# Retimed ScalarE copies out of PSUM (block sums, feature sum, transposed x, projections, score row) within each row group's chunk loop

A Trainium2 kernel in raw Bass, reviewed for correctness before it was run.

## The reference

~~~python
import numpy as np
import jax
import jax.numpy as jnp
def _softmax(x, axis=-1):
    return jax.nn.softmax(x, axis=axis)
def _gelu(x):
    return jax.nn.gelu(x, approximate=True)
def _silu(x):
    return jax.nn.silu(x)
def _sigmoid(x):
    return jax.nn.sigmoid(x)
def _layernorm(x, axis=-1, eps=1e-05):
    m = jnp.mean(x, axis=axis, keepdims=True)
    v = jnp.var(x, axis=axis, keepdims=True)
    return (x - m) / jnp.sqrt(v + eps)
def _scatter_add(tgt, idx, src, axis=0):
    return tgt.at[idx].add(src)
def _segment_sum(src, seg, n):
    return jax.ops.segment_sum(src, seg, n)
kernel_name = 'mk_adj_resnorm_d4_adj_r2_af7c5c'
def setup_inputs(seed: int=0):
    np.random.seed(seed)
    _w = jnp.asarray
    def _rec_inputs():
        import jax
        import jax.numpy as jnp
        _gk = jax.random.key(seed)
        x = -0.006082 + 1.001 * jax.random.normal(jax.random.fold_in(_gk, 1), (4096, 64), jnp.float32)
        _w = (1.0 + jnp.arange(4096, dtype=jnp.float32)) ** (-0.5)
        _w = _w / _w.mean()
        _pij = jnp.clip(0.000976562 * _w[:, None] * _w[None, :], 0.0, 1.0)
        _a = jax.random.uniform(jax.random.fold_in(_gk, 2), (4096, 4096)) < _pij
        adj = _a.astype(jnp.int32)
        return (x, adj)
    x, adj = _rec_inputs()
    def _L0_gnn_setup():
        import jax, jax.numpy as jnp
        import numpy as np
        ALPHA = 0.2
        NEG_INF = -9000000000000000.0
        key = jax.random.key(seed)
        k1, k2, k3, k4 = jax.random.split(key, 4)
        N, F_IN, F_OUT = (512, 64, 64)
        h = jax.random.normal(k1, (N, F_IN), dtype=jnp.float32)
        adj = jax.random.randint(k2, (N, N), 0, 2, dtype=jnp.int32)
        lim_W = 1.414 * np.sqrt(6.0 / (F_IN + F_OUT))
        W = jax.random.uniform(k3, (F_IN, F_OUT), minval=-lim_W, maxval=lim_W, dtype=jnp.float32)
        lim_a = 1.414 * np.sqrt(6.0 / (2 * F_OUT + 1))
        a = jax.random.uniform(k4, (2 * F_OUT, 1), minval=-lim_a, maxval=lim_a, dtype=jnp.float32)
        return {'h': h, 'adj': adj, 'W': W, 'a': a}
    _L0_gnn_all = _L0_gnn_setup()
    _L0_gnn_in = {k: v for k, v in _L0_gnn_all.items() if k in ('W', 'a')}
    del _L0_gnn_all
    def _L1_gnn_setup():
        import jax, jax.numpy as jnp
        import numpy as np
        N = 4096
        F_IN = 64
        F_OUT = 64
        NEG_SLOPE = 0.01
        MASK_FILL = -1000000000000.0
        key = jax.random.key(seed)
        k1, k2, k3, k4 = jax.random.split(key, 4)
        x = jax.random.normal(k1, (N, F_IN), dtype=jnp.float32)
        adj_matrix = jax.random.randint(k2, (N, N), 0, 2, dtype=jnp.int32)
        W = jax.random.normal(k3, (F_IN, F_OUT), dtype=jnp.float32) * (1.0 / np.sqrt(F_IN))
        a = jax.random.normal(k4, (2 * F_IN, 1), dtype=jnp.float32) * (1.0 / np.sqrt(2 * F_IN))
        return {'x': x, 'adj_matrix': adj_matrix, 'W': W, 'a': a}
    _L1_gnn_all = _L1_gnn_setup()
    _L1_gnn_in = {k: v for k, v in _L1_gnn_all.items() if k in ('W', 'a')}
    del _L1_gnn_all
    def _L2_gnn_setup():
        import jax, jax.numpy as jnp
        import numpy as np
        N = 4096
        D = 64
        NEG_INF = -9000000000000000.0
        LEAKY_SLOPE = 0.01
        key = jax.random.key(seed)
        k1, k2, k3 = jax.random.split(key, 3)
        h = jax.random.normal(k1, (N, D), dtype=jnp.float32)
        adj = jax.random.randint(k2, (N, N), 0, 2, dtype=jnp.int32)
        bound = float(np.sqrt(6.0 / (2 * D + 1)))
        a = jax.random.uniform(k3, (2 * D, 1), dtype=jnp.float32, minval=-bound, maxval=bound)
        return {'h': h, 'adj': adj, 'a': a}
    _L2_gnn_all = _L2_gnn_setup()
    _L2_gnn_in = {k: v for k, v in _L2_gnn_all.items() if k in ('a',)}
    del _L2_gnn_all
    def _L3_gnn_setup():
        import jax, jax.numpy as jnp
        import numpy as np
        ALPHA = 0.2
        NEG_BIG = jnp.float32(-9000000000000000.0)
        key = jax.random.key(seed)
        k1, k2, k3, k4 = jax.random.split(key, 4)
        N, F_IN, F_OUT = (4096, 64, 64)
        inputs = jax.random.normal(k1, (N, F_IN), dtype=jnp.float32)
        adj = jax.random.randint(k2, (N, N), 0, 2, dtype=jnp.int32)
        gain = 1.414
        lim_w = gain * np.sqrt(6.0 / (F_IN + F_OUT))
        W = jax.random.uniform(k3, (F_IN, F_OUT), dtype=jnp.float32, minval=-lim_w, maxval=lim_w)
        lim_a = gain * np.sqrt(6.0 / (2 * F_OUT + 1))
        a = jax.random.uniform(k4, (2 * F_OUT, 1), dtype=jnp.float32, minval=-lim_a, maxval=lim_a)
        return {'inputs': inputs, 'adj': adj, 'W': W, 'a': a}
    _L3_gnn_all = _L3_gnn_setup()
    _L3_gnn_in = {k: v for k, v in _L3_gnn_all.items() if k in ('W', 'a')}
    del _L3_gnn_all
    return {'x': x, 'adj': adj, 'L0_gnn_W': _L0_gnn_in['W'], 'L0_gnn_a': _L0_gnn_in['a'], 'L1_gnn_W': _L1_gnn_in['W'], 'L1_gnn_a': _L1_gnn_in['a'], 'L2_gnn_a': _L2_gnn_in['a'], 'L3_gnn_W': _L3_gnn_in['W'], 'L3_gnn_a': _L3_gnn_in['a']}
def reference(x, adj, L0_gnn_W, L0_gnn_a, L1_gnn_W, L1_gnn_a, L2_gnn_a, L3_gnn_W, L3_gnn_a):
    import jax
    import jax.numpy as jnp
    def _L0_gnn_ref(h, adj, W, a):
        import jax, jax.numpy as jnp
        import numpy as np
        ALPHA = 0.2
        NEG_INF = -9000000000000000.0
        F_OUT = W.shape[1]
        Wh = h @ W
        a1, a2 = (a[:F_OUT, 0], a[F_OUT:, 0])
        e = (Wh @ a1)[:, None] + (Wh @ a2)[None, :]
        e = jax.nn.leaky_relu(e, negative_slope=ALPHA)
        scores = jnp.where(adj > 0, e, jnp.float32(NEG_INF))
        attention = jax.nn.softmax(scores, axis=1)
        h_prime = attention @ Wh
        return jax.nn.elu(h_prime)
    def _L1_gnn_ref(x, adj_matrix, W, a):
        import jax, jax.numpy as jnp
        import numpy as np
        N = 4096
        F_IN = 64
        F_OUT = 64
        NEG_SLOPE = 0.01
        MASK_FILL = -1000000000000.0
        h = x @ W
        a1 = a[:F_OUT, 0]
        a2 = a[F_OUT:, 0]
        f1 = h @ a1
        f2 = h @ a2
        e = jax.nn.leaky_relu(f1[:, None] + f2[None, :], NEG_SLOPE)
        e = jnp.where(adj_matrix > 0, e, MASK_FILL)
        attention = jax.nn.softmax(e, axis=1)
        h_prime = attention @ h
        return jax.nn.elu(h_prime)
    def _L2_gnn_ref(h, adj, a):
        import jax, jax.numpy as jnp
        import numpy as np
        N = 4096
        D = 64
        NEG_INF = -9000000000000000.0
        LEAKY_SLOPE = 0.01
        a1 = a[:D, 0]
        a2 = a[D:, 0]
        src = h @ a1
        dst = h @ a2
        e = src[:, None] + dst[None, :]
        e = jnp.where(e > 0, e, LEAKY_SLOPE * e)
        e = jnp.where(adj > 0, e, NEG_INF)
        attention = jax.nn.softmax(e, axis=1)
        h_prime = attention @ h
        return h_prime
    def _L3_gnn_ref(inputs, adj, W, a):
        import jax, jax.numpy as jnp
        import numpy as np
        ALPHA = 0.2
        NEG_BIG = jnp.float32(-9000000000000000.0)
        Wh = inputs @ W
        F_out = W.shape[1]
        a_src = a[:F_out, 0]
        a_dst = a[F_out:, 0]
        e = (Wh @ a_src)[:, None] + (Wh @ a_dst)[None, :]
        e = jnp.where(e > 0, e, ALPHA * e)
        scores = jnp.where(adj > 0, e, NEG_BIG)
        attention = jax.nn.softmax(scores, axis=1)
        h_prime = attention @ Wh
        return jax.nn.elu(h_prime)
    x = _layernorm(x + _L0_gnn_ref(x, adj, L0_gnn_W, L0_gnn_a), axis=-1)
    x = _layernorm(x + _L1_gnn_ref(x, adj, L1_gnn_W, L1_gnn_a), axis=-1)
    x = _layernorm(x + _L2_gnn_ref(x, adj, L2_gnn_a), axis=-1)
    x = _layernorm(x + _L3_gnn_ref(x, adj, L3_gnn_W, L3_gnn_a), axis=-1)
    return x
_drawn_inputs = setup_inputs
def setup_inputs(seed=0):
    import zlib
    import numpy as np
    out = dict(_drawn_inputs(seed))
    spreads = {}
    factors = {}
    for name, (base, spread) in spreads.items():
        noise = np.random.default_rng([zlib.crc32(name.encode()), seed]).standard_normal(out[name].shape)
        drawn = base * np.exp(spread * noise) if base else spread * noise
        out[name] = jnp.asarray(drawn.astype(out[name].dtype))
    for name, factor in factors.items():
        out[name] = (out[name] * factor).astype(out[name].dtype)
    return out
~~~

## The kernel before

This version passed the check below.

Parts that the change does not touch are left out, as marked.

~~~python
from contextlib import ExitStack
import concourse.bass as bass
from concourse import mybir
from concourse.alu_op_type import AluOpType as ALU
ACT = mybir.ActivationFunctionType
AX_X = mybir.AxisListType.X
F32 = mybir.dt.float32
F16 = mybir.dt.float16
FP8 = mybir.dt.float8e4
U8 = mybir.dt.uint8
U32 = mybir.dt.uint32
I32 = mybir.dt.int32
RMAX = bass.bass_isa.ReduceOp.max
P = 128
N = 4096
D = 64
L = 4
NB = N // P
G = 8
GB = NB // G
GN = N // G
SLOPES = (0.2, 0.01, 0.01, 0.2)
HAS_ELU = (1.0, 1.0, 0.0, 1.0)
EPS = 1e-5
EDGE = 2.0
EDGE_BYTE = 64.0
EDGE_WORD = 0x40404040
S_COL, D_COL, H_COL = 0, 1, 2
PW = H_COL + D
EPI = 12
CT = 2
NC = NB // CT
ERING = 4
TRING = 8
SRING = 3
AHEAD = 12
VT = 4
NV = NB // VT
EARLY = 24
XPARTS = 4
BANKS = 7
F = D + 1
UP = 128.0
LOW = 4096.0
MAX_RANGE = 18.0
MAX_ABOVE = 2.0
MAX_SQUARE = 4761.0
K = 2.0 ** 40
ACT_TILES_FIRST = (2, 2, 1, 2)
ACT_TILES = (1, 2, 1, 2)
SETUP_AT, COPY_AT = (1, 2, 3, 4, 6), (7, 9)
SPREAD_AT, SROW_AT = (9, 10, 11, 12), 13
EVACUATE_AT = 3
HSUM_AT, HCOPY_AT = 1, 3
RECIP_AT, EXP_AT, ELU_AT, VARIANCE_AT = 8, 11, 11, 13
VARIANCE_SOON = 12
DMAX_AT, V_AT = 8, 11
SPLIT_AT, LOWS_AT = (12, 13, 14, 15), (14, 15)
SHIFT_AT, LOW6_AT = 8, 12
LATE_AT = 13
class Bag:
    pass
def place(nc, ctx):
    m = Bag()
    def sb(name, shape, dt):
        return ctx.enter_context(nc.sbuf_tensor(name, shape, dt))
    m.mask = sb("mask", [P, G, NB, GN], FP8)
    m.x = sb("x", [P, NB, D], F32)
    m.stage = sb("stage", [P, SRING, CT, GN], I32)
    m.proj = sb("proj", [P, NB, PW + 1], F32)
    m.shared = sb("shared", [P, 2 * VT * F], F32)
    m.xT = m.shared[0:D, 0:GN]
    m.t2 = m.shared[:, 0:GB * D].rearrange("p (b n) -> p b n", b=GB)
    m.squared = m.t2
    m.vals = sb("vals", [P, NB * 4 * F], F16)
    m.srow = sb("srow", [P, 2, GN], F32)
    m.steps = sb("steps", [P, TRING, CT, GN], FP8)
    m.edges = sb("edges", [P, ERING, 2, CT, GN], FP8)
    m.nd = sb("nd", [P, GB, F], F32)
    m.sums = sb("sums", [P, 4, GB, F], F32)
    low = m.sums[:, 2:4, :, :].rearrange("p a b n -> p (a b n)")
    m.t0 = low[:, 0:GB * F].rearrange("p (b n) -> p b n", b=GB)
    m.t1 = low[:, GB * F:GB * (F + D)].rearrange("p (b n) -> p b n", b=GB)
    m.small = sb("small", [P, 8, GB], F32)
    m.halfneg = sb("halfneg", [P, GB], F32)
    m.ident = sb("ident", [P, P], F32)
    m.ones = sb("ones", [P, P], F32)
    m.wall = sb("wall", [D, L, PW], F32)
    m.par = sb("par", [P, L, 2], F32)
    m.wcur = sb("wcur", [D, PW], F32)
    m.pcur = sb("pcur", [P, 2], F32)
    m.hsum = sb("hsum", [P, F], F32)
    m.cols = sb("cols", [P, 9, NB], F32)
    m.stats = sb("stats", [P, 32], F32)
    m.bad = sb("bad", [P, 1], I32)
    m.ps = ctx.enter_context(nc.psum_tensor("ps", [P, 8, 512], F32))
    return m
def apart(eng, turn):
    if not isinstance(turn, int):
        eng.nop(nofuse=True)
def general(nc, m, x, out):
    with ExitStack() as ctx:
        def sem(name):
            return ctx.enter_context(nc.semaphore("g_" + name))
        x_loaded = sem("x_loaded")
        par_ready = sem("par_ready")
        xT_in_psum = sem("xT_in_psum")
        xT_ready = sem("xT_ready")
        proj_in_psum = sem("proj_in_psum")
        proj_ready = sem("proj_ready")
        hsum_in_psum = sem("hsum_in_psum")
        hsum_ready = sem("hsum_ready")
        dneg_ready = sem("dneg_ready")
        dmin_ready = sem("dmin_ready")
        dve_step = sem("dve_step")
        acc_step = sem("acc_step")
        accT_in_psum = sem("accT_in_psum")
        chain = sem("chain")
        rows_in_psum = sem("rows_in_psum")
        rows_ready = sem("rows_ready")
        low_ready = sem("low_ready")
        score_ready = sem("score_ready")
        exp_ready = sem("exp_ready")
        prob_ready = sem("prob_ready")
        prob_used = sem("prob_used")
        epi = epilogue_semaphores(sem)
        out_done = sem("out_done")
        f = m.vals[:].bitcast(F32)
        def region(k, n=1):
            return f[:, k * GN:(k + n) * GN]
        acc = region(0)
        rows = region(1, 2).rearrange("p (r i) -> p r i", r=2)
        score = region(3, 2).rearrange("p (r i) -> p r i", r=2)
        prob = region(5, 2).rearrange("p (r i) -> p r i", r=2)
        stage = m.stage[:].bitcast(F32).rearrange("p a t n -> p (a t) n")
        diag = stage[:, 0:2, :]
        cols = stage[:, 2, :]
        dshift = cols[:, 0:NB]
        dslope = cols[:, NB:2 * NB]
        dneg = cols[:, 2 * NB:3 * NB]
        dnegmax = cols[:, 3 * NB:3 * NB + 1]
        dmin_neg = cols[:, 3 * NB + 1:3 * NB + 2]
        mu, q, top, r1, r2, q2 = (cols[:, 4 * NB + GB * k:4 * NB + GB * (k + 1)] for k in range(6))
        mask8 = m.mask[:].bitcast(U8)
        slope = m.pcur[:, 0:1]
        scol = m.proj[:, :, S_COL]
        dcol = m.proj[:, :, D_COL]
        block = ctx.enter_context(nc.Block())
        @block.tensor
        def _(pe):
            bad = pe.value_load(m.bad[0:1, 0:1], min_val=0, max_val=1)
            with pe.If(bad > 0):
                with pe.Fori(0, L) as l:
                    pe.wait_ge(par_ready, l + 1)
                    apart(pe, l)
                    pe.wait_ge(epi.x_ready, l * G + 1)
                    apart(pe, l)
                    for c in range(G):
                        if c >= 1:
                            pe.wait_ge(xT_ready, l * G + c)
                            apart(pe, l)
                        for b in range(GB):
                            last = nc.tensor.transpose(m.ps[0:D, 0, b * P:(b + 1) * P], m.x[:, c * GB + b, :], m.ident[:])
                        last.then_inc(xT_in_psum, 1)
                        pe.wait_ge(xT_ready, l * G + c + 1)
                        apart(pe, l)
                        if c >= 1:
                            pe.wait_ge(proj_ready, l * G + c)
                            apart(pe, l)
                        for b in range(GB):
                            last = nc.tensor.matmul(m.ps[:, 1, b * PW:(b + 1) * PW], m.xT[:, b * P:(b + 1) * P], m.wcur[:],
                                                    start=b == 0, stop=b == GB - 1, skip_group_check=True)
                        last.then_inc(proj_in_psum, 1)
                    pe.wait_ge(proj_ready, l * G + G)
                    apart(pe, l)
                    for b in range(NB):
                        last = nc.tensor.matmul(m.ps[:, 2, 0:D + 1], m.ones[:], m.proj[:, b, H_COL:],
                                                start=b == 0, stop=b == NB - 1)
                    last.then_inc(hsum_in_psum, 1)
                    with pe.Fori(0, G) as g:
                        k = l * G + g
                        pe.wait_ge(acc_step, k * NB + NB)
                        apart(pe, k)
                        for b in range(GB):
                            last = nc.tensor.transpose(m.ps[:, 3, b * P:(b + 1) * P], acc[:, b * P:(b + 1) * P], m.ident[:])
                        last.then_inc(accT_in_psum, 1)
                        pe.wait_ge(chain, k * 7 + 7)
                        apart(pe, k)
                        for r in range(2):
# ... lines 190 to 444 left out
def fast(nc, m, x_in, adjT, ws, wTs, avecs, out):
    with ExitStack() as ctx:
        def sem(name):
            return ctx.enter_context(nc.semaphore("f_" + name))
# ... lines 449 to 498 left out
        ROW = 5
# ... lines 500 to 517 left out
        def values32(k, first):
            flat = m.sums[:] if first else m.stage[:].bitcast(F32)
            flat = flat.rearrange("p a b n -> p (a b n)")
            n = k % slots(first)
            return flat[:, n * VT * 2 * F:(n + 1) * VT * 2 * F].rearrange("p (t n) -> p t n", t=VT)
        def slots(first):
            return 2 if first else 4
        def dm_step(l, part):
            return 3 * l - 1 + part
# ... lines 527 to 531 left out
        def act_tiles(c, first):
            return ACT_TILES[c % 4] if not first else ACT_TILES_FIRST[c % 4]
        def dve_steps(l, g, c, first):
            def made(first, chunks):
                return sum(act_tiles(n, first) < CT for n in range(chunks))
            here = g * made(first, NC) + made(first, c + 1)
            return here if first else (l - 1) * (G * made(False, NC)) + (G * made(True, NC) + here)
        def d_column(g, last_layer):
            return dlast if g == G - 1 and not last_layer else dneg
        @block.sync
        def _(sp):
# ... lines 543 to 563 left out
        def _(pe):
            pe.wait_ge(w_loaded, 160)
            pe.wait_ge(ident_ready, 1)
            for l in range(L):
                wt = m.ident[0:D, 0:D] if l == 2 else wT[:, (0, 1, None, 2)[l], :]
                last = nc.tensor.matmul(m.ps[0:D, 0, 2 * l:2 * l + 2], wt, avec[:, l, :], start=True, stop=True,
                                        skip_group_check=True)
# ... lines 571 to 615 left out
            def spread_next(g, b):
                block_j = (g + 1) % G * GB + b
                done = spread(m.proj[:, block_j, S_COL:S_COL + 1], 7, b)
                if b == GB - 1:
                    done.then_inc(srow_in_psum, 1)
            def layer(l, first, last_layer):
                if first:
                    spread_dmax(l)
                for g in range(G):
                    set_up = not last_layer if g >= 2 else g == 0 and not first
                    j = l * G + g - 2
                    for c in range(NC):
# ... lines 628 to 635 left out
                        for t, b in tiles:
# ... lines 637 to 641 left out
                            elif t == 0 and not first:
                                pe.wait_ge(sums_read, l * NB - GB + block_i % GB + 1 if block_i < GB else l * NB)
                                apart(pe, l)
                            i = slice(b * P, (b + 1) * P)
# ... lines 646 to 652 left out
                        if c < NC - 1:
                            last.then_inc(edges_used, 1)
                        if g == 1 and c == HSUM_AT:
                            pe.wait_ge(hpart_step, l * G + G)
                            apart(pe, l)
# ... lines 658 to 665 left out
                            hs.then_inc(hsum_in_psum, 1)
                        if set_up and c in SETUP_AT:
                            if c == SETUP_AT[0]:
                                pe.wait_ge(srow_ready, l * G + g)
                                apart(pe, l)
                            if c == SETUP_AT[0] and g == 2:
                                pe.wait_ge(hsum_ready, l + 1)
                                apart(pe, l)
                            setup(j, (g - 2) % G, SETUP_AT.index(c), l if g >= 2 else l - 1)
                        if g == G - 1 and not last_layer and c == DMAX_AT:
                            spread_dmax(l + 1)
                        if c in SPREAD_AT and not (g == G - 1 and last_layer):
                            if c == SPREAD_AT[0]:
                                if not first or g >= 1:
                                    pe.wait_ge(srow_ready, l * G + g)
                                    apart(pe, l)
                                if set_up:
                                    pe.wait_ge(proj_ready, j + 1)
                                    apart(pe, j)
                                if g == 1:
                                    pe.wait_ge(hsum_ready, l + 1)
                                    apart(pe, l)
                                if g == G - 1 or first and g == 0:
                                    pe.wait_ge(shift_ready, l + 2 if g else 1)
                                    apart(pe, l)
                            spread_next(g, SPREAD_AT.index(c))
                        if g == 0 and not first and c == LATE_AT:
                            pe.wait_ge(srow_ready, l * G + 1)
                            apart(pe, l)
                            for step in range(GB + 1):
                                setup(l * G - 1, G - 1, step, l - 1)
            layers(pe, layer)
            pe.wait_ge(bad_ready, 1)
            nc.tensor.matmul(m.ps[:, 7, 0:1], m.ones[:], bad, start=True, stop=True).then_inc(bad_in_psum, 1)
        @block.scalar
        def _(act):
            def copy_proj(g, bank):
                return nc.scalar.copy(m.proj[:, g * GB:(g + 1) * GB, 0:PW],
                                      m.ps[:, bank, 0:GB * PW].rearrange("p (b n) -> p b n", b=GB))
            def squares(g):
                return nc.scalar.activation(m.squared, m.proj[:, g * GB:(g + 1) * GB, H_COL:PW], ACT.Square,
                                            accum_out=fsquare[:, g:g + 1])
            def steps(l, g, c, first, last_layer):
                n = (l * G + g) * NC + c
                if not first or n >= TRING:
                    act.wait_ge(edges_ready, n - TRING + 1)
                    apart(act, n)
                if c == 0 and first and g == 0:
                    act.wait_ge(i_srow_ready, 1)
                elif c == 0:
                    act.wait_ge(srow_ready, l * G + g)
                    apart(act, l)
                if first and g == 0 and c == 0:
                    act.wait_ge(dm_ready, 1)
                elif not first and g == 0 and c * CT in (0, EARLY, EARLY + GB):
                    act.wait_ge(dm_ready, dm_step(l, (0, EARLY, EARLY + GB).index(c * CT)))
                    apart(act, l)
                if g == G - 1 and not last_layer and c == 0:
                    act.wait_ge(dlast_ready, l + 1)
                    apart(act, l)
                for u in range(act_tiles(c, first)):
                    t = c * CT + u
                    last = nc.scalar.activation(m.steps[:, c % TRING, u, :], m.srow[:, g % 2, :], ACT.Relu, scale=-1.0,
                                                bias=d_column(g, last_layer)[:, t:t + 1], saturate=False)
                last.then_inc(step_act, 1)
            for g in range(0, G, 2):
                act.wait_ge(i_xT_in_psum, g + 1)
                nc.scalar.copy(xT_all[:, g * GN:(g + 1) * GN], m.ps[0:D, g, :]).then_inc(i_xT_ready[0], 1)
            for g in range(G):
                act.wait_ge(i_proj_in_psum, g + 1)
                copy_proj(g, g).then_inc(i_proj_ready, 1)
            for g in range(G):
                act.wait_ge(i_proj_ready, g + 1)
                if g >= 1:
                    act.wait_ge(square_ready, g)
                squares(g).then_inc(square_ready, 1)
            def make_v(l, part, first):
                t = slice(0, NB) if first else (slice(0, EARLY), slice(EARLY, EARLY + GB), slice(EARLY + GB, NB))[part]
                act.wait_ge(dm_ready, 1 if first else dm_step(l, part))
                apart(act, l)
                nc.scalar.activation(v[:, t], dm[:, t], ACT.Exp)
                nc.scalar.activation(vs[:, t], dm[:, t], ACT.Exp, scale=slope).then_inc(exp_ready, 1)
                act.wait_ge(exp_ready, 1 if first else dm_step(l, part))
                apart(act, l)
                nc.scalar.activation(m.cols[:, 3:5, t], m.cols[:, 3:5, t], ACT.Copy, scale=UP * LOW).then_inc(v_ready, 1)
            def split(l, k, first):
                n = l * NV + k
                act.wait_ge(val_ready, n + 1)
                apart(act, n)
                if k < EARLY // VT and not first:
                    act.wait_ge(edges_used, (l * G - 1) * (NC - 1) + 2 * k + 2)
                    apart(act, l)
                nc.scalar.activation(vals[:, k * VT:(k + 1) * VT, 0:2, :].rearrange("p t k n -> p t (k n)"),
                                     values32(k, first), ACT.Copy, scale=1.0 / LOW).then_inc(high_ready, 1)
            def row_exponentials(l):
                act.wait_ge(row_step, l * ROW + 3)
                apart(act, l)
                nc.scalar.activation(u, u, ACT.Exp)
                nc.scalar.activation(us, us, ACT.Exp).then_inc(u_ready, 1)
            def evacuate(k, g):
                if not isinstance(k, int) or k >= 1:
                    act.wait_ge(epi.x_ready, k)
                    apart(act, k)
                for b in range(GB):
                    act.wait_ge(sums_in_psum, k * GB + b + 1)
                    apart(act, k)
                    nc.scalar.copy(m.sums[:, :, b, :], m.ps[:, (g * GB + b) % BANKS, 0:4 * F].rearrange(
                        "p (n f) -> p n f", n=4)).then_inc(sums_read, 1)
            def copies(l, j, g, step):
                if step == 0:
                    act.wait_ge(xT_in_psum, j + 1)
                    apart(act, j)
                    act.wait_ge(square_ready, j + G)
                    apart(act, j)
                    nc.scalar.copy(m.xT, m.ps[0:D, 7, :]).then_inc(xT_ready, 1)
                if step == 1:
                    act.wait_ge(proj_in_psum, j + 1)
                    apart(act, j)
                    if g == 0:
                        act.wait_ge(row_step, l * ROW + ROW)
                        apart(act, l)
                        act.wait_ge(hpart_step, l * G + G)
                        apart(act, l)
                    copy_proj(g, 7).then_inc(proj_ready, 1)
                    act.wait_ge(proj_ready, j + 1)
                    apart(act, j)
                    squares(g).then_inc(square_ready, 1)
                    act.wait_ge(square_ready, j + G + 1)
                    apart(act, j)
            def copy_srow(l, g):
                act.wait_ge(srow_in_psum, l * G + g + 1)
                apart(act, l)
                nc.scalar.activation(m.srow[:, (g + 1) % 2, :], m.ps[:, 7, :], ACT.Copy, scale=K).then_inc(srow_ready, 1)
            def layer(l, first, last_layer):
                for g in range(G):
                    k = l * G + g - 1
                    early = g == G - 1 and not last_layer
                    for c in range(NC):
                        steps(l, g, c, first, last_layer)
                        if c == SROW_AT and not (g == G - 1 and last_layer):
                            copy_srow(l, g)
                        if g == 0 and first:
                            if c == 0:
                                make_v(l, 0, True)
                                split(l, 0, True)
                            if c % 2 == 0 and c // 2 + 1 < NV:
                                split(l, c // 2 + 1, True)
                            if c == NC - 2:
                                row_exponentials(l)
                            continue
                        if g == 0 and c < 2:
                            split(l, EARLY // VT - 2 + c, False)
                        if c == EVACUATE_AT:
                            evacuate(k, (g - 1) % G)
                        if g == 1 and c == HCOPY_AT:
                            act.wait_ge(hsum_in_psum, l + 1)
                            apart(act, l)
                            nc.scalar.copy(m.hsum[:], m.ps[:, 7, 256:256 + F]).then_inc(hsum_ready, 1)
                        if c in COPY_AT and g == 0:
                            copies(l - 1, k - 1, G - 2, COPY_AT.index(c))
                        if c in COPY_AT and g >= 2 and not last_layer:
                            copies(l, k - 1, g - 2, COPY_AT.index(c))
                        if g == 0 and c == V_AT:
                            make_v(l, 1, False)
                        if early and c == V_AT:
                            make_v(l + 1, 0, False)
                        if early and c in SPLIT_AT:
                            split(l + 1, SPLIT_AT.index(c), False)
                        if c == EXP_AT:
                            epilogue_exp(nc, act, m, epi, k)
                        if g == 0 and c == V_AT + 1:
                            split(l, NV - 2, False)
                        if g == 0 and c == LATE_AT:
                            for step in range(2):
                                copies(l - 1, k, G - 1, step)
                            make_v(l, 2, False)
                            split(l, NV - 1, False)
                    if g == 0 and not first:
                        row_exponentials(l)
            layers(act, layer)
            evacuate(L * G - 1, G - 1)
            epilogue_exp(nc, act, m, epi, L * G - 1)
        @block.vector
        def _(dve):
            nc.vector.memset(m.ones[:], 1.0)
            nc.vector.memset(m.halfneg[:], -0.5)
            nc.vector.memset(m.proj[:, :, PW], 1.0)
            nc.vector.memset(bad, 0.0)
            for l in range(L):
                nc.vector.memset(m.par[:, l, 0:1], SLOPES[l])
                last = nc.vector.memset(m.par[:, l, 1:2], HAS_ELU[l])
            last.then_inc(const_ready, 1)
            dve.wait_ge(const_ready, 1)
            def make_mask(n):
                if n < G * NC:
                    c = n % NC
                    dve.wait_ge(adj_loaded[n % SRING], 16 * (n // SRING + 1))
                    nc.vector.tensor_scalar(m.mask[:, n // NC, c * CT:(c + 1) * CT, :], m.stage[:, n % SRING, :, :],
                                            0, EDGE, ALU.is_gt, ALU.mult, saturate=False).then_inc(masked, 1)
            def param(col, l):
                return nc.vector.tensor_copy(m.pcur[:, col:col + 1],
                                             m.par[:, bass.ds(l, 1), col:col + 1].rearrange("p a n -> p (a n)"))
            def weights(l):
                return nc.vector.tensor_copy(m.wcur[:], m.wall[:, bass.ds(l, 1), :].rearrange("p a n -> p (a n)"))
            dve.wait_ge(ident_ready, 1)
            nc.vector.tensor_copy(m.wall[:, 2, H_COL:], m.ident[0:D, 0:D])
            param(0, 0)
            param(1, 0)
            dve.wait_ge(w_loaded, 160)
            dve.wait_ge(wa_in_psum, 1)
            for c in range(2):
                last = nc.vector.tensor_copy(m.wall[:, :, c], m.ps[0:D, 0, 0:2 * L].rearrange(
                    "p (l c) -> p l c", c=2)[:, :, c])
            last.then_inc(wa_ready, 1)
            dve.wait_ge(wa_ready, 1)
            weights(0).then_inc(w_ready, 1)
            for g in range(1, G, 2):
                dve.wait_ge(i_xT_in_psum, g + 1)
                nc.vector.tensor_copy(xT_all[:, g * GN:(g + 1) * GN], m.ps[0:D, g, :]).then_inc(i_xT_ready[1], 1)
            for n in range(AHEAD // 2):
                make_mask(n)
            dve.wait_ge(i_srow_in_psum, 1)
            nc.vector.tensor_scalar(m.srow[:, 0, :], m.ps[:, 0, :], K, None, ALU.mult).then_inc(i_srow_ready, 1)
            for n in range(AHEAD // 2, AHEAD):
                make_mask(n)
            def find_dmax(blocks):
                nc.vector.tensor_reduce(dmax, m.proj[:, 0:blocks, D_COL], op=ALU.max, axis=AX_X
                                        ).then_inc(dmax_ready, 1)
            def find_shift(l):
                dve.wait_ge(dmax_in_psum, l + 1)
                apart(dve, l)
                nc.vector.tensor_reduce(shift, m.ps[:, 7, 0:P], op=ALU.max, axis=AX_X).then_inc(shift_ready, 1)
                dve.wait_ge(shift_ready, l + 1)
                apart(dve, l)
            def subtract_shift(t):
                nc.vector.tensor_scalar(dneg[:, t], m.proj[:, t, D_COL], -K, None, ALU.mult)
                nc.vector.tensor_scalar(dm[:, t], m.proj[:, t, D_COL], shift, None, ALU.subtract).then_inc(dm_ready, 1)
            def low_part(l, k, first):
                n = l * NV + k
                dve.wait_ge(high_ready, n + 1)
                apart(dve, n)
                nc.vector.scalar_tensor_tensor(
                    vals[:, k * VT:(k + 1) * VT, 2:4, :].rearrange("p t k n -> p t (k n)"),
                    vals[:, k * VT:(k + 1) * VT, 0:2, :].rearrange("p t k n -> p t (k n)"),
                    -LOW, values32(k, first), ALU.mult, ALU.add).then_inc(low_ready, 1)
            def row_factors(l):
                nc.vector.tensor_scalar(q, m.proj[:, :, S_COL], shift, None, ALU.add).then_inc(row_step, 1)
                nc.vector.tensor_reduce(edge_cases[:, 0:1], dm, op=ALU.max, axis=AX_X)
                dve.wait_ge(row_step, l * ROW + 1)
                apart(dve, l)
                nc.vector.scalar_tensor_tensor(top, q, slope, q, ALU.mult, ALU.max).then_inc(row_step, 1)
                nc.vector.tensor_reduce(edge_cases[:, 1:2], dm, op=ALU.min, axis=AX_X)
                dve.wait_ge(row_step, l * ROW + 2)
                apart(dve, l)
                nc.vector.scalar_tensor_tensor(us, q, slope, top, ALU.mult, ALU.subtract)
                nc.vector.tensor_tensor(u, q, top, ALU.subtract).then_inc(row_step, 1)
                nc.vector.tensor_reduce(edge_cases[:, 2:3], fsquare, op=ALU.max, axis=AX_X).then_inc(row_step, 1)
                dve.wait_ge(row_step, l * ROW + 4)
                apart(dve, l)
                nc.vector.tensor_scalar(over[:, 0:1], edge_cases[:, 0:1], MAX_ABOVE, bad, ALU.is_gt, ALU.max)
                nc.vector.tensor_scalar(over[:, 1:2], edge_cases[:, 1:2], -MAX_RANGE, None, ALU.is_lt)
                nc.vector.tensor_scalar(over[:, 2:3], edge_cases[:, 2:3], MAX_SQUARE, None, ALU.is_gt
                                        ).then_inc(row_step, 1)
                dve.wait_ge(row_step, l * ROW + 5)
                apart(dve, l)
                nc.vector.tensor_reduce(bad, over, op=ALU.max, axis=AX_X)
            def low_factors(l):
                dve.wait_ge(u_ready, l + 1)
                apart(dve, l)
                nc.vector.tensor_scalar(q, u, 1.0 / LOW, None, ALU.mult)
                nc.vector.tensor_scalar(top, us, 1.0 / LOW, None, ALU.mult).then_inc(factors_ready, 1)
            def steps(l, g, c, first, last_layer):
                n = (l * G + g) * NC + c
                if c == 0 and not (first and g == 0):
                    dve.wait_ge(srow_ready, l * G + g)
                    apart(dve, l)
                if act_tiles(c, first) < CT:
# ... lines 943 to 945 left out
                    for u in range(act_tiles(c, first), CT):
                        t = c * CT + u
                        last = nc.vector.tensor_scalar(m.steps[:, c % TRING, u, :], m.srow[:, g % 2, :],
                                                       d_column(g, last_layer)[:, t:t + 1], EDGE, ALU.is_lt, ALU.mult,
                                                       saturate=False)
                    last.then_inc(step_dve, 1)
            def edges(l, g, c, first):
# ... lines 953 to 968 left out
                nc.vector.tensor_tensor(edges32[:, slot, 1, :, :], steps32[:, tslot, :, :], mask32[:, g, t, :],
                                        ALU.bitwise_and).then_inc(edges_ready, 1)
            def layer(l, first, last_layer):
                if first:
                    dve.wait_ge(i_proj_ready, G)
# ... lines 974 to 980 left out
                for g in range(G):
                    k = l * G + g - 1
                    early = g == G - 1 and not last_layer
                    for c in range(NC):
                        if first:
                            make_mask(g * NC + c + AHEAD)
                        late = g == 0 and not first and c == LATE_AT
                        if late:
                            edges(l, g, c, first)
# ... lines 990 to 993 left out
                            apart(dve, l)
                        if g == G - 2 and c == NC - 2 and not last_layer:
                            dve.wait_ge(dlast_ready, l + 1)
                            apart(dve, l)
                        if c < NC - 1:
                            steps(l, g, c + 1, first, last_layer)
                        elif g < G - 1:
                            steps(l, g + 1, 0, first, last_layer)
                        elif not last_layer:
                            dve.wait_ge(dm_ready, dm_step(l + 1, 0))
                            apart(dve, l)
# ... lines 1005 to 1015 left out
                        if g == 0 and not first:
# ... lines 1017 to 1024 left out
                            if c == LOW6_AT:
                                low_part(l, NV - 2, False)
                                param(1, l)
                            if c == LATE_AT:
                                low_part(l, NV - 1, False)
                            if c == NC - 1:
                                dve.wait_ge(square_ready, l * G + G)
                                apart(dve, l)
                                row_factors(l)
                                if not last_layer:
                                    weights(l + 1).then_inc(w_ready, 1)
                        if g == 1 and c == 0:
                            low_factors(l)
                        if g == G - 3 and c == 0 and not last_layer:
                            nc.vector.tensor_copy(dlast, dneg).then_inc(dlast_ready, 1)
                        if early:
# ... lines 1041 to 1050 left out
                        if not first or g >= 1:
                            if c == RECIP_AT:
                                epilogue_recip(nc, dve, m, epi, k)
                            if c == ELU_AT:
                                epilogue_elu(nc, dve, m, epi, k)
                            if c == (VARIANCE_AT if g >= 1 else VARIANCE_SOON):
                                epilogue_variance(nc, dve, m, epi, k)
            layers(dve, layer)
# ... lines 1059 to 1067 left out
        def _(pool):
# ... lines 1069 to 1073 left out
            def values(l, k, first):
                n = l * NV + k
                t = slice(k * VT, (k + 1) * VT)
                part = 0 if k < EARLY // VT else k - EARLY // VT + 1
                pool.wait_ge(v_ready, 1 if first else dm_step(l, part))
                apart(pool, l)
                if k >= slots(first) or not first:
# ... lines 1081 to 1086 left out
            def sum_features(l):
                for g in range(1, G):
                    a = m.proj[:, 0:GB, H_COL:] if g == 1 else hpart
                    if g >= 2:
                        pool.wait_ge(hpart_step, l * G + g - 1)
                        apart(pool, l)
                    nc.gpsimd.tensor_tensor(hpart, a, m.proj[:, g * GB:(g + 1) * GB, H_COL:], ALU.add
                                            ).then_inc(hpart_step, 1 if g < G - 1 else 2)
            def add_sums(k, g):
                pool.wait_ge(sums_read, (k + 1) * GB)
# ... lines 1097 to 1105 left out
                nc.gpsimd.tensor_tensor(m.nd[:], m.sums[:, 0, :, :], m.sums[:, 1, :, :], ALU.add
                                        ).then_inc(epi.nd_ready, 1)
            def layer(l, first, last_layer):
                for g in range(G):
                    k = l * G + g - 1
                    early = g == G - 1 and not last_layer
                    if g == 0 and first:
                        for n in range(NV):
# ... lines 1114 to 1151 left out
def kernel(x, adj, L0_gnn_W, L0_gnn_a, L1_gnn_W, L1_gnn_a, L2_gnn_a, L3_gnn_W, L3_gnn_a):
# ... lines 1153 to 1162 left out
    for name, value in given.items():
        a = _np.ascontiguousarray(value)
        arrays[f"in_{name}_dram"] = a
        args.append(nc.dram_tensor(f"in_{name}_dram", a.shape, _mybir.dt.from_np(a.dtype), kind="ExternalInput").ap())
    out = nc.dram_tensor("out_0_dram", (4096, 64), _mybir.dt.float32, kind="ExternalOutput").ap()
# ... lines 1168 to 1171 left out
~~~

## The change

The change places ScalarE's PSUM copies later in each group of 16 chunks, so that ScalarE is less often parked on a semaphore while TensorE is still producing the data. The block sums and the feature sum move to chunk 4, the two set-up copies to chunks 8 and 10, and the next score row to chunk 15. Group 0 keeps its score-row copy at `LATE_AT`, because the late projection set-up there needs bank 7 free.

~~~diff
--- before.py
+++ after.py
@@ -47,12 +47,12 @@
 MAX_SQUARE = 4761.0
 K = 2.0 ** 40
 ACT_TILES_FIRST = (2, 2, 1, 2)
 ACT_TILES = (1, 2, 1, 2)
-SETUP_AT, COPY_AT = (1, 2, 3, 4, 6), (7, 9)
-SPREAD_AT, SROW_AT = (9, 10, 11, 12), 13
-EVACUATE_AT = 3
-HSUM_AT, HCOPY_AT = 1, 3
+SETUP_AT, COPY_AT = (1, 2, 3, 4, 6), (8, 10)
+SPREAD_AT, SROW_AT = (9, 10, 11, 12), 15
+EVACUATE_AT = 4
+HSUM_AT, HCOPY_AT = 1, 4
 RECIP_AT, EXP_AT, ELU_AT, VARIANCE_AT = 8, 11, 11, 13
 VARIANCE_SOON = 12
 DMAX_AT, V_AT = 8, 11
 SPLIT_AT, LOWS_AT = (12, 13, 14, 15), (14, 15)
@@ -801,9 +801,9 @@
                     k = l * G + g - 1
                     early = g == G - 1 and not last_layer
                     for c in range(NC):
                         steps(l, g, c, first, last_layer)
-                        if c == SROW_AT and not (g == G - 1 and last_layer):
+                        if c == (SROW_AT if g >= 1 else LATE_AT) and not (g == G - 1 and last_layer):
                             copy_srow(l, g)
                         if g == 0 and first:
                             if c == 0:
                                 make_v(l, 0, True)
~~~

## The check

The check is the build for the chip, then a run in the instruction-level simulator with its race detector on. The run must end, and the outputs must be finite and agree with the reference within bounds. The ways it can end:

A. it passes
B. a data race: two accesses to the same memory (SBUF, PSUM or DRAM) that nothing orders, a PSUM bank conflict among them
C. a semaphore race: a wait that different increments can meet, or an increment or clear that is not ordered with a wait and can change what the wait sees
D. deadlock or hang: instructions wait on each other for ever, whether the build finds the cycle, the simulator stops, or the run times out
E. NaN or inf turns up in an output or on the way
F. wrong values: finite, but they differ from the reference by more than the check allows
G. a read of memory that was never written or still holds another tile's data, or an access out of bounds
H. the build refuses the kernel: no space, an operand or instruction that the hardware rules do not allow, or a check of the builder such as low-precision accumulation
I. the chip stops the program with an error

## The review, before the run

The change only moves ScalarE instructions within its own stream. No count, address or wait target changes. The risks are therefore a wait cycle, or an ordering that came only from ScalarE's program order.

**How far ScalarE can run ahead.** `steps` waits `edges_ready >= n - TRING + 1`, so position c needs only the edges of chunk c-8. Position 4 needs chunk 12 of the previous group. Positions 8, 10 and 15 need chunks 0, 2 and 7.

**Block sums, chunk 4.** TensorE may stop at chunk 0 on `sums_read`. Block 4g+3 shares its bank with block 4(g-1), and at a layer start blocks 0..3 reuse the banks of blocks 28..31. VectorE can then get about four chunks ahead (`ERING`). ScalarE still reaches position 4, and `evacuate` needs only `epi.x_ready` (GpSimd, previous group) and `sums_in_psum` (previous group). There is no cycle. Splits 4 and 5 at c = 0, 1 wait for 10 and 12 used chunks of the old group, which are already done.

**Feature sum, chunk 4.** In group 1 TensorE writes it at chunk 1, possibly after waiting for the first evacuated block. `evacuate` still precedes the `m.hsum` copy in the same iteration. TensorE overwrites that bank at chunk 9 only after `hsum_ready`.

**Set-up copies, chunks 8 and 10.**
- `xT_in_psum` comes from TensorE chunk 4. TensorE then waits for `xT_ready` at chunk 6, while ScalarE needs only edges 0.
- `proj_in_psum` comes from TensorE chunk 6. TensorE waits for `proj_ready` at chunk 9, while ScalarE needs only edges 2.
- VectorE waits on the new projections near chunk 8 (`SHIFT_AT`, and the maximum in the last group). ScalarE's position 10 needs nothing that VectorE produces after that.

**Shared buffer.** `m.xT`, `m.t2` and `m.squared` alias. The squares end at position 10 with ScalarE's own `square_ready` wait, still before `EXP_AT = 11`. The later epilogue stages that follow the exponential keep their ordering. Old uses of `t2` are closed by the `x_ready` wait at position 4, before the `xT` write at 8.

**Score row, chunk 15.**
- `srow_in_psum` comes from TensorE chunk 12.
- VectorE wants the row at its chunk 15, in `steps(l, g + 1, 0, ...)`. ScalarE's position 15 needs edges 7, not edges 15.
- Overwriting `srow[(g + 1) % 2]` now happens after more VectorE edges than before, so the write-after-read is safer.
- Bank 7 is rewritten at chunk 1 or 9 of the next group, behind `pe.wait_ge(srow_ready, l * G + g)`.

**Group 0.** TensorE at chunk 13 waits `srow_ready >= l * G + 1` before the late set-up, and ScalarE runs the late copies at chunk 13. A row copy at 15 would close a cycle here. `SROW_AT if g >= 1 else LATE_AT` keeps it at 13, ahead of those copies in the loop body, exactly as before. The first layer's `continue` also comes after it.

**Least trusted place.** In the last group of a layer, splits 1 and 2 (chunks 13, 14) now precede the row copy. VectorE's chunk 15 thus indirectly waits for `val_ready` of k = 1, 2. GpSimd's `values` needs `v_ready` from position 11 and a free staging slot. With four slots, k < 4 should reuse slots freed a layer earlier. Split 2 needs six used chunks. None of this needs VectorE chunk 15, though part of GpSimd's program is not shown.

**Counts and numerics.** `srow_ready` still rises once per group except the last of the last layer. `sums_read`, `proj_ready` and `hsum_ready` are unchanged. The values are identical. PSUM collisions count per bank and quadrant (the Trainium skill, "PSUM — Partial Sum Buffer"), and each bank-7 handover whose code is shown keeps an explicit semaphore.

A 91, B 3, C 1, D 4, E 0, F 1, G 0, H 0, I 0

Forecast: A

## The result

The version passed the check.

## An earlier try

An earlier version of this change deadlocked:

~~~text
DeadlockException: Deadlock detected!
simulate(): machine quiescent with 52 timeline(s) still parked — deadlock:
  core 0 I-10698: parked on SemWait { wait: SyncWait { sync_type: semaphore, id: 147, ant_name: Some("f_edges_used"), wait_mode: sem_ge_imm, wait_value: Some(16), wait_reg: None }, receive_overhead_ns: 11 }
  core 0 I-14929: parked on SemWait { wait: SyncWait { sync_type: semaphore, id: 143, ant_name: Some("f_hsum_ready"), wait_mode: sem_ge_imm, wait_value: Some(1), wait_reg: None }, receive_overhead_ns: 8 }
  core 0 I-169: parked on SemWait { wait: SyncWait { sync_type: semaphore, id: 114, ant_name: Some("f_masked"), wait_mode: sem_ge_imm, wait_value: Some(34), wait_reg: None }, receive_overhead_ns: 0 }
  core 0 I-8243: parked on SemWait { wait: SyncWait { sync_type: semaphore, id: 142, ant_name: Some("f_hsum_in_psum"), wait_mode: sem_ge_imm, wait_value: Some(1), wait_reg: None }, receive_overhead_ns: 8 }
  core 0 I-8245: parked on DeviceAcquire { device: Engine { engine: Activation, component: WAIT_STAGE }, role: OTHER, parts: DeviceParts { mask: 65535, mode: 0 } }
[cut]
~~~

From that version to this one:

~~~diff
--- before.py
+++ after.py
@@ -45,19 +45,19 @@
 MAX_RANGE = 18.0
 MAX_ABOVE = 2.0
 MAX_SQUARE = 4761.0
 K = 2.0 ** 40
 ACT_TILES_FIRST = (2, 2, 1, 2)
 ACT_TILES = (1, 2, 1, 2)
 SETUP_AT, COPY_AT = (1, 2, 3, 4, 6), (8, 10)
 SPREAD_AT, SROW_AT = (9, 10, 11, 12), 15
 EVACUATE_AT = 4
-HSUM_AT, HCOPY_AT = 1, 3
+HSUM_AT, HCOPY_AT = 1, 4
 RECIP_AT, EXP_AT, ELU_AT, VARIANCE_AT = 8, 11, 11, 13
 VARIANCE_SOON = 12
 DMAX_AT, V_AT = 8, 11
 SPLIT_AT, LOWS_AT = (12, 13, 14, 15), (14, 15)
 SHIFT_AT, LOW6_AT = 8, 12
 LATE_AT = 13
 class Bag:
     pass
 def place(nc, ctx):
~~~

## Which parts matter

Each of these was run through the same check:

- the change without its part at lines 51 to 54 (from `SETUP_AT, COPY_AT = (1, 2, 3, 4, 6), (7, 9)`) of the kernel before: passed the check
- the change without its part at lines 805 to 805 (from `if c == SROW_AT and not (g == G - 1 and last_layer):`) of the kernel before: deadlocked ("DeadlockException: Deadlock detected! / simulate(): machine quiescent with 5 timeline(s) still parked — deadlock: /   core 0 I-11880: parked on SemWait { wait: SyncWait { sync_type: semaphore, id: 125, ant_name: Some("f_proj_ready"), wait_mode: sem_ge_reg, wait_value: None, wait_reg: Some("DVE_tmp_11586") }, receive_overhead_ns: 11 }")

## Why

The change moves ScalarE instructions within ScalarE's own program and leaves every wait target and increment alone. It can therefore hold only if no ScalarE wait now stands in front of an instruction that the awaited engine needs first. Two placements decide this, and both were run.

**Feature sum against block sums, group 1.** In ScalarE's loop body `if c == EVACUATE_AT:` stands above `if g == 1 and c == HCOPY_AT:`. With both at 4, the block sums leave PSUM first, and only then does ScalarE wait on `hsum_in_psum`.

The order matters because of the banks. `evacuate` reads bank `(g * GB + b) % BANKS`, with `GB` 4 and `BANKS` 7. Group 1 therefore uses banks 4, 5, 6 and 0, and bank 0 still holds group 0's first block until ScalarE copies it. TensorE's feature sum comes later, at `c == HSUM_AT`, which is chunk 1.

The earlier try had `HCOPY_AT` 3 and `EVACUATE_AT` 4.
- ScalarE's order was the `hsum_in_psum` wait, then `evacuate`.
- TensorE's order was chunk 0 of group 1, which needs bank 0 back, then the feature sum in chunk 1.
- ScalarE thus waited for TensorE's feature sum, and TensorE waited for ScalarE's evacuation.

The tool text fits. A timeline is parked on `f_hsum_in_psum` with wait value 1, and another on `f_edges_used` with wait value 16. Group 0 gives 15 increments of `edges_used` (`if c < NC - 1:`), so the sixteenth belongs to chunk 0 of group 1, which had not finished. TensorE's own parked wait is not in the printed text, and its bank wait for this layer is in lines left out, so that link is inferred. The step from that try to this version is the single line that sets `HCOPY_AT` to 4.

**Score row, group 0 of a later layer.** At chunk 13 TensorE executes `pe.wait_ge(srow_ready, l * G + 1)` and then the late set-up. At its own chunk 13 ScalarE runs `copies(l - 1, k, G - 1, step)`, whose first wait is `xT_in_psum`, which that set-up produces. The row copy must therefore come before the late copies in ScalarE's order. `(SROW_AT if g >= 1 else LATE_AT)` keeps it there.

Without that part, the row copy sits at 15, behind the late copies. ScalarE waits for TensorE's set-up and TensorE waits for ScalarE's row copy. That run deadlocked. Its one printed wait is on `f_proj_ready` with a register named `DVE_tmp_11586`. That reads as VectorE waiting downstream for projections ScalarE never copied, not as a member of the cycle.

**Score row, other groups.** At chunk 15 ScalarE's wait in `steps` asks for `edges_ready` only up to chunk 7 (`n - TRING + 1`), and the row copy waits for TensorE's last spread, at chunk 12. Before the last group, VectorE first needs the new row at its own chunk 15, in `steps(l, g + 1, 0, first, last_layer)`; the last group's call is in lines left out. Where the next group sets up, it writes bank 7 at chunk 1 behind `pe.wait_ge(srow_ready, l * G + g)`. Otherwise bank 7 is next written by the feature sum, the spreads or, after the last layer, the matmul on `bad`.

**Set-up copies at 8 and 10.** Their ScalarE positions need edges 0 and 2. Both follow the `x_ready` wait at 4, and the squares end before `EXP_AT` at 11, so the shared buffer keeps its order as far as the printed code shows; the epilogue's own code is left out.

**What is not settled.** The run without the constants passed, but with `SROW_AT` at 13 the conditional changes nothing, so it says only that the old schedule works. The copies at 8 and 10 were never run away from the rest; how much slack they have is not run. No timing was shown, so whether ScalarE stalls less is open.

## On a chip

The simulator pass does not show that real engine timing keeps bank 7's readers and writers apart. For the handovers whose code is printed, the increment sits on the ScalarE copy, VectorE reduction or TensorE instruction itself, which the Trainium skill ("PSUM — Partial Sum Buffer") gives as the safe form. The handovers in lines left out rest on the simulator pass alone, and any gain in speed rests on nothing shown.

## The review in hindsight

The forecast was right. The deciding step was the group 0 paragraph: "A row copy at 15 would close a cycle here", with the conditional keeping the copy ahead of the late copies. The run without that line deadlocked, as the step predicts.

The feature-sum step also found the right order: "`evacuate` still precedes the `m.hsum` copy in the same iteration". It was right but incomplete. It says TensorE writes the sum "possibly after waiting for the first evacuated block", and never states that the order of those two `if` statements is all that prevents a deadlock. The review had already noted that block 4g+3 shares its bank with block 4(g-1). For g = 1 that puts chunk 0 of TensorE behind the evacuation, and the feature sum in chunk 1 behind chunk 0. One more line would have shown that `HCOPY_AT` below `EVACUATE_AT` hangs, as the earlier try did.

The place given least trust, the splits ahead of the row copy in a layer's last group, caused nothing in this run.

## What to carry to other kernels

When a wait or a copy moves within an in-order engine's program, list what now stands behind each wait and ask whether the awaited engine needs any of that first, directly or through another engine. Two constants that name positions in one loop can be coupled: here `HCOPY_AT` must not be below `EVACUATE_AT`, and when they are equal the order of the `if` statements in the body decides. Check the special trips separately, since one position suited groups 1 and up and deadlocked when it was used for group 0 as well.
